# A change to a kernel

A Trainium2 kernel in raw Bass. Each change is traced through the code before it is run; then its result is given, and at the end why.

## The inputs

From the reference program:

~~~python
kernel_name = 'mk_flamingo_gated_d2_seqx_r4_350b77'
~~~

The reference program's inputs, by name, type and shape:

~~~text
x: float32 [8, 112, 256]
ctx_1024: float32 [8, 375, 256]
g_xattn: float32 [2]
g_ffn: float32 [2]
L0_xattn_gamma_x: float32 [256]
L0_xattn_beta_x: float32 [256]
L0_xattn_gamma_l: float32 [256]
L0_xattn_beta_l: float32 [256]
L0_xattn_Wq: float32 [256, 512]
L0_xattn_Wkv: float32 [256, 1024]
L0_xattn_Wo: float32 [512, 256]
L0_ffn_gate_w: float32 [256, 8]
L0_ffn_bias: float32 [8]
L0_ffn_up_w: float32 [8, 256, 1024]
L0_ffn_up_b: float32 [8, 1024]
L0_ffn_down_w: float32 [8, 1024, 256]
L0_ffn_down_b: float32 [8, 256]
L0_ffn_sw_up: float32 [256, 1024]
L0_ffn_sb_up: float32 [1024]
L0_ffn_sw_down: float32 [1024, 256]
L0_ffn_sb_down: float32 [256]
L1_xattn_Wq: float32 [256, 256]
L1_xattn_bq: float32 [256]
L1_xattn_Wk: float32 [256, 256]
L1_xattn_bk: float32 [256]
L1_xattn_Wv: float32 [256, 256]
L1_xattn_bv: float32 [256]
L1_xattn_Wo: float32 [256, 256]
L1_xattn_bo: float32 [256]
L1_ffn_sim_matrix: float32 [256, 16]
L1_ffn_gates: float32 [16]
L1_ffn_q_proj: float32 [16, 256, 64]
L1_ffn_k_proj: float32 [16, 256, 64]
L1_ffn_v_proj: float32 [16, 256, 64]
L1_ffn_o_proj: float32 [16, 64, 256]
~~~

## The kernel

This version passes the check below. Parts that the changes do not touch are left out, as marked.

~~~python
from contextlib import ExitStack
import numpy as np
import concourse.bass as bass
from concourse import mybir
F32 = mybir.dt.float32
F32R = mybir.dt.float32r
ALU = mybir.AluOpType
ACT = mybir.ActivationFunctionType
AX = mybir.AxisListType.X
P = 128
B, TQ, D = 8, 112, 256
TK = 375
TOK = B * TQ
KC = D // P
# ... lines 15 to 20 left out
FM = FF // P
# ... lines 22 to 24 left out
E1, DH2 = 16, 64
EPS = 1e-5
# ... lines 27 to 30 left out
def build(nc, a, out, xs, ys):
    ctx = ExitStack()
    with ctx:
        def sb(name, shape, dt=F32):
            return ctx.enter_context(nc.sbuf_tensor(name, shape, dt))
        def sem(name):
            return ctx.enter_context(nc.semaphore(name))
        ps = ctx.enter_context(nc.psum_tensor("ps", [P, 8, 512], F32))
# ... lines 39 to 45 left out
        ones = sb("ones", [P, P])
        mhalf = sb("mhalf", [P, 32])
        phalf = sb("phalf", [P, 32])
        x = sb("x", [TQ, B, D])
        xn = sb("xn", [TQ, B, D])
        xnT = sb("xnT", [P, KC, TOK])
        OT = sb("OT", [P, 4, TOK])
        gate = sb("gate", [P, 4])
        tgate = sb("tgate", [P, 4])
        affine = sb("affine", [P, 4, KC])
        st6 = sb("st6", [TQ, B, 6])
        mv = sb("mv", [TQ, B, 2])
        veps = sb("veps", [TQ, B])
        rstd = sb("rstd", [TQ, B])
# ... lines 60 to 62 left out
        wbuf0 = sb("wbuf0", [P, 2 * FM * D])
        acc = sb("acc", [TQ, B, D])
# ... lines 65 to 68 left out
        wT = sb("wT", [E0 + 1, TOK])
# ... lines 70 to 72 left out
        dnb = sb("dnb", [E0 + 1, D])
        before = sb("before", [TQ, TQ])
# ... lines 75 to 87 left out
        yo = sb("yo", [SLOT, 2, D])
        w1 = sb("w1", [P, 4, KC, D])
        b1 = sb("b1", [P, 2, KC])
        bv = sb("bv", [P, D])
        bo = sb("bo", [P, D])
        simm = sb("simm", [P, KC, E1])
        simsq = sb("simsq", [P, KC, E1])
        gates = sb("gates", [P, E1])
        sgate = sb("sgate", [P, E1])
        rw = sb("rw", [TQ, B, E1])
# ... lines 98 to 105 left out
        n2 = sb("n2", [TQ, B + E1])
        rn2 = sb("rn2", [TQ, B + E1])
# ... lines 108 to 111 left out
        def layout(start, *shapes):
            views, at = [], start
            for shape in shapes:
                n = int(np.prod(shape[1:]))
                names = " ".join("abcd"[:len(shape) - 1])
                v = arena[0:shape[0], at:at + n].rearrange(
                    f"p ({names}) -> p {names}", **dict(zip("abcd", shape[1:])))
                views.append(v)
                at += n
            assert at <= ARENA, at
            return views
        (wq, wkv, wo, cx_0, cx_1, hat_0, hat_1, kvin_0, kvin_1, kaug_0, kaug_1, v_0, v_1, qa_0, qa_1, probs, pT,
         ) = layout(0, [P, KC, H0, P], [P, KC, 1024], [P, 4, D], [CR, 3, D], [CR, 3, D],
                    [CR, 3, D], [CR, 3, D], [P, KC, NKP0], [P, KC, NKP0], [P, H0, NKP0], [P, H0, NKP0],
                    [KP0, 4, 512], [KP0, 4, 512], [P, H0, TQ], [P, H0, TQ], [TQ, 4, NKP0], [KP0, 4, 4 * TQ])
        cx, hat, kvin, kaug = (cx_0, cx_1), (hat_0, hat_1), (kvin_0, kvin_1), (kaug_0, kaug_1)
        v0, qaug = (v_0, v_1), (qa_0, qa_1)
        (kT, vc, vm_0, vm_1, qt, qm_1, probs1, pT1,
         ) = layout(0, [P, B, KC, TK], [CR, B, 3, D], [CR, 3, H1, 32], [CR, 3, H1, 32], [P, KC, TQ],
                    [P, H1, TQ], [TQ, 4, TK], [CR, 8, 3 * TQ])
        qm_0 = OT[:, 2:4, :].rearrange("p c q -> p (c q)").rearrange("p (h q) -> p h q", h=H1)
        vm, qm = (vm_0, vm_1), (qm_0, qm_1)
        NEAR = 5
        near = wbuf0[:, 0:NEAR * KC * TK].rearrange("p (b c k) -> p b c k", b=NEAR, c=KC)
# ... lines 136 to 145 stand in the diff
        sw_u = wbuf0[:, 0:FM * D].rearrange("p (c n) -> p c n", c=KC)
        sw_d = wbuf0[:, FM * D:2 * FM * D].rearrange("p (m n) -> p m n", m=FM)
        (got,) = layout(ARENA - 6144, [TQ, 2 * B, D])
        flat = OT[:, :, :].rearrange("p c q -> p (c q)")
        hs = flat[:, 0:16 * TQ].rearrange("p (k n) -> p k n", k=4)
        he = flat[:, 0:2048].rearrange("p (k m n) -> p k m n", k=2, m=FM)
        xg = flat[:, 2048:2816].rearrange("p (k n) -> p k n", k=3)
        xgT = flat[:, 2816:3328].rearrange("p (k c n) -> p k c n", k=2, c=KC)
        s_const, s_x, s_w0, s_small, s_w1, s_wF = (sem(n) for n in (
            "consts_loaded", "x_loaded", "w_l0_loaded", "small_loaded", "w_l1_loaded", "w_l1ffn_loaded"))
        s_cx = [sem("ctx_loaded_even"), sem("ctx_loaded_odd")]
        s_fill = sem("constants_made")
        s_seen = sem("waits_seen")
        s_tanh = sem("gates_tanh")
        s_stat, s_rstd, s_xn = sem("stats_done"), sem("rstd_done"), sem("xn_done")
        s_xt, s_xte = sem("xn_transposed"), sem("xnT_ready")
        s_op = sem("outproj_done")
        s_cst, s_cstat, s_crstd, s_hat, s_lat = (sem(n) for n in (
            "ctx_partial_stats", "ctx_stats", "ctx_rstd", "ctx_normed", "latents_in"))
        s_link_v, s_link_p, s_link_a = sem("vector_chain"), sem("pool_chain"), sem("scalar_chain")
        def ring(tag):
            return {n: sem(f"{tag}_{n}") for n in (
                "t1", "q", "k", "v", "t1e", "qe", "ke", "ve", "s", "max", "exp", "rinv",
                "norm", "pt", "pte", "pv", "ote")}
        L0, L1 = ring("l0"), ring("l1")
        s_qt = sem("l1_q_biased")
# ... lines 172 to 177 stand in the diff
        s_shw, s_wd = sem("shared_w_loaded"), sem("down_w_loaded")
        s_wu = [sem(f"up_w_loaded_{k}") for k in range(3)]
        s_up, s_gelu, s_down, s_acc = (sem(n) for n in ("sh_up", "sh_gelu", "sh_down", "sh_acc"))
        s_zero, s_mask, s_rank, s_idx, s_own = (sem(n) for n in (
            "slots_cleared", "chosen_mask", "ranks_counted", "slots_known", "tile_owner_known"))
        s_scat = sem("rows_scattered")
        s_xg = [sem(f"slot_rows_loaded_{k}") for k in range(3)]
        s_xgt, s_xgte = sem("slot_rows_transposed"), sem("slot_rowsT_ready")
        s_bt, s_wdc = sem("tile_bias_ready"), sem("tile_down_w_ready")
        s_eup, s_egelu, s_edown, s_ye = (sem(n) for n in ("e_up", "e_gelu", "e_down", "e_y_ready"))
        s_yst = [sem("y_stored_even"), sem("y_stored_odd")]
        s_mstat, s_mrstd, s_mnorm = sem("moe_pair_stats"), sem("moe_pair_rstd"), sem("rows_combined")
        s_near, s_far, s_kv, s_kve, s_vm = (sem(n) for n in (
            "ctxT_near_loaded", "ctxT_far_loaded", "kv_products", "kv_ready", "values_spread"))
        s_got = [sem(f"y_gathered_{b}") for b in range(B)]
        s_wt, s_wte = sem("wT_done"), sem("wT_ready")
        s_gsq, s_gmm, s_gpow, s_gz, s_gexp, s_grw = (sem(n) for n in (
            "squares_ready", "gating_products", "gating_norms", "gating_z", "gating_exp", "gating_ready"))
        s_gsum = sem("gating_sums")
        s_sge, s_sgz = sem("gates_exp"), sem("gates_loaded")
        (s_xb, s_m, s_mx, s_qkv, s_qk, s_qkTe, s_sc, s_scm, s_nm, s_ex, s_ri, s_p2, s_p2e, s_o, s_att, s_mixd, s_mt,
         s_mte) = (sem("f_" + n) for n in (
             "xb", "qkv_products", "mix_step", "qkv_ready", "qk_transposed", "qkT_ready", "scores", "masked", "max",
             "exp", "rinv", "p_transposed", "pT_ready", "o", "att", "mixed", "mix_transposed", "mixT_ready"))
        s_mixg = sem("f_group_used")
        s_out, s_y = sem("out_stored"), sem("y_ready")
        block = ctx.enter_context(nc.Block())
        @block.sync
        def _(sp):
# ... lines 207 to 219 left out
            small = [
# ... lines 221 to 229 left out
                (bv[:, :], a["bv"].rearrange("(a n) -> a n", a=1).broadcast_to([P, D])),
                (bo[:, :], a["bo"].rearrange("(a n) -> a n", a=1).broadcast_to([P, D])),
                (simm[:, :, :], a["sim"].rearrange("(c p) e -> p c e", p=P)),
                (gates[:, :], a["gates"].rearrange("(a n) -> a n", a=1).broadcast_to([P, E1])),
# ... lines 234 to 239 left out
            for k, name in enumerate(("w1q", "w1k", "w1v", "w1o")):
                sp.dma_start(w1[:, k], a[name].rearrange("(c p) n -> p c n", p=P)).then_inc(s_w1, 16)
# ... lines 242 to 246 left out
            for k in range(3):
                sp.dma_start(xs[k * B * TQ:(k + 1) * B * TQ, :].rearrange("(t p) d -> p t d", p=TQ), acc[:, :, :])\
                  .then_inc(s_zero, 16)
            sp.wait_ge(s_op, B)
# ... lines 251 to 294 left out
        def _(pool):
            pool.memset(ones[:, :], 1.0).then_inc(s_fill, 1)
            pool.memset(mhalf[:, :], -0.5).then_inc(s_fill, 1)
# ... lines 298 to 302 left out
            pool.memset(acc[:, :, :], 0.0).then_inc(s_fill, 1)
            pool.wait_ge(s_fill, N_FILL)
            chain = [0]
            def link(ins):
                chain[0] += 1
                ins.then_inc(s_link_p, 1)
                pool.wait_ge(s_link_p, chain[0])
            def tile_rstd(k):
                pool.wait_ge(s_stat, k + 1)
                link(pool.tensor_scalar(veps[:, :], mv[:, :, 1], EPS, None, ALU.add))
                pool.tensor_tensor(rstd[:, :], veps[:, :], mhalf[0:TQ, 0:B], ALU.pow).then_inc(s_rstd, 1)
            def ctx_norm(n, p, late=False):
                pool.wait_ge(s_cstat, n + 1)
                hold(pool, s_seen)
                pool.tensor_scalar(vepsc[:, :], mvc[:, :, 1], EPS, None, ALU.add).then_inc(s_crstd, 1)
                pool.wait_ge(s_crstd, 2 * n + 1)
                pool.tensor_tensor(rstdc[:, :], vepsc[:, :], mhalf[0:CR, 0:3], ALU.pow).then_inc(s_crstd, 1)
# ... lines 320 to 323 left out
                for t in range(3):
                    ins = pool.tensor_scalar(hat[p][:, t, :], cx[p][:, t, :], mvc[:, t, 0:1], rstdc[:, t:t + 1],
                                             ALU.subtract, ALU.mult)
                ins.then_inc(s_hat, 1)
            def latents(n, p):
                if positive(n - 1):
                    pool.wait_ge(L0["v"], (n - 1) * 4)
                pool.tensor_copy(kvin[p][:, :, TK:NK0], xnT[:, :, bass.ds(n * TQ, TQ)]).then_inc(s_lat, 1)
            ctx_norm(0, 0)
            tile_rstd(0)
            tile_rstd(1)
            pool.wait_ge(s_xte, B)
# ... lines 336 to 342 left out
            tile_rstd(2)
            pool.wait_ge(s_zero, 16 * 3)
            pool.wait_ge(s_idx, 1)
            for k in range(2):
                for b in range(B):
                    pool.indirect_dma_start(
                        out=xs, out_offset=bass.IndirectOffsetOnAxis(ap=sloti[:, k * B + b:k * B + b + 1], axis=0),
                        in_=xn[:, b, :], in_offset=None).then_inc(s_scat, 16)
# ... lines 351 to 358 left out
            def pair_rstd(k):
                pool.wait_ge(s_mstat, k + 1)
                link(pool.tensor_scalar(veps[:, 2 * k:2 * k + 2], mv[:, 2 * k:2 * k + 2, 1], EPS, None, ALU.add))
                pool.tensor_tensor(rstd[:, 2 * k:2 * k + 2], veps[:, 2 * k:2 * k + 2], mhalf[0:TQ, 0:2], ALU.pow)\
# ... lines 363 to 376 left out
            def spread(n):
                pool.wait_ge(s_kve, 4 * n + 4)
                if n == 0:
                    pool.wait_ge(s_fill, N_FILL + 2)
                if n >= 2:
                    pool.wait_ge(L1["pv"], (n - 1) * 4)
                src = vc[:, n].rearrange("p j (g o d) -> p j g o d", o=2, d=DH1)
                dst = vm[n % 2].rearrange("p j (g o) d -> p j g o d", o=2)
                bias = bv[0:CR, :].rearrange("p (g o d) -> p g o d", o=2, d=DH1)
                for j in range(3):
                    for o in (0, 1):
# ... lines 388 to 397 stand in the diff
                    pool.wait_ge(s_m, (n - 1) * 8)
                pool.tensor_copy(xb[p], xnT[:, :, bass.ds(n * TQ, TQ)]).then_inc(s_xb, 1)
            f_rows(0, 0)
            f_rows(1, 1)
            with pool.Fori(0, 3) as i:
                f_rows(i * 2 + 2, 0)
                f_rows(i * 2 + 3, 1)
        @block.scalar
        def _(act):
            def xnT_out(k, scale, bias):
                for t in range(B):
                    act.wait_ge(s_xt, k * B + t + 1)
                    for c in range(KC):
                        src = ps[:, t, c * TQ:(c + 1) * TQ]
                        dst = xnT[:, c, t * TQ:(t + 1) * TQ]
                        if scale is None:
                            ins = act.activation(dst, src, ACT.Copy)
                        else:
                            ins = act.activation(dst, src, ACT.Identity, scale=affine[:, scale, c:c + 1],
                                                 bias=affine[:, bias, c:c + 1])
                    ins.then_inc(s_xte, 1)
# ... lines 419 to 426 left out
            def l0_q(n, p):
                for k in range(2):
# ... lines 429 to 432 left out
                    act.activation(qaug[p][:, 4 * k:4 * k + 4, :].rearrange("p h q -> p (h q)"),
                                   ps[:, bank, 0:4 * TQ], ACT.Copy, scale=qsign[:, 0:1]).then_inc(L0["qe"], 1)
            def l0_v(n, p, j):
# ... lines 436 to 438 left out
                act.activation(v0[p][:, j, :], ps[0:KP0, L0_BANK["v", j], :], ACT.Copy).then_inc(L0["ve"], 1)
# ... lines 440 to 446 left out
            def l0_pt(g):
# ... lines 448 to 450 left out
                act.activation(pT[:, g % 4, :], ps[0:KP0, 2 + g % 2, 0:4 * TQ], ACT.Copy).then_inc(L0["pte"], 1)
            def l0_ot(n):
                act.wait_ge(L0["pv"], (n + 1) * H0 // 2)
                act.activation(OT[:, :, bass.ds(n * TQ, TQ)], ps[:, 4, 0:4 * TQ].rearrange("p (c q) -> p c q", c=4),
                               ACT.Copy).then_inc(L0["ote"], 1)
# ... lines 456 to 470 left out
            xnT_out(0, 2, 3)
# ... lines 472 to 480 left out
            act.activation(tgate[:, :], gate[:, :], ACT.Tanh).then_inc(s_tanh, 1)
            act.activation(sgate[:, :], gates[:, :], ACT.Exp, scale=-1.0).then_inc(s_sge, 1)
            xnT_out(1, None, None)
# ... lines 484 to 494 left out
            act.activation(wT[:, 0:4 * TQ], ps[0:E0 + 1, 7, 0:4 * TQ], ACT.Copy).then_inc(s_wte, 1)
            for u in range(FM, 2 * FM):
                sh_gelu(u)
                if u == FM + 2:
                    act.wait_ge(s_wt, 2)
                    act.activation(wT[:, 4 * TQ:], ps[0:E0 + 1, 7, 0:4 * TQ], ACT.Copy).then_inc(s_wte, 1)
# ... lines 501 to 510 left out
            def kv_out(n):
                for k in range(KC):
                    act.wait_ge(s_kv, 4 * n + k + 1)
                    act.activation(kT[:, n, k, :], ps[:, k, 0:TK], ACT.Identity, bias=b1[:, 1, k:k + 1]).then_inc(s_kve, 1)
                act.wait_ge(s_kv, 4 * n + 3)
                act.activation(vc[:, n, 0:2, :].rearrange("p j d -> p (j d)"), ps[0:CR, 2, :], ACT.Copy).then_inc(s_kve, 1)
                act.wait_ge(s_kv, 4 * n + 4)
                act.activation(vc[:, n, 2, :], ps[0:CR, 3, 0:D], ACT.Copy).then_inc(s_kve, 1)
            def rowsT_out(t):
# ... lines 520 to 525 stand in the diff
                    rowsT_out(t)
            def l1_exp(n, h):
                g = n * H1 + h
                act.wait_ge(L1["max"], g + 1)
                if positive(g - 3):
                    act.wait_ge(L1["pt"], g - 3)
                if h == 0 and n >= 2:
                    act.wait_ge(s_rall, n - 1)
                act.activation(probs1[:, h % 4, :], ps[0:TQ, h % 2, 0:TK], ACT.Exp, bias=negmax[0:TQ, h % 2:h % 2 + 1],
                               accum_out=rsum1[:, n % 2, HEADS[h]:HEADS[h] + 1]).then_inc(L1["exp"], 1)
            def l1_pt(g):
                act.wait_ge(L1["pt"], g + 1)
# ... lines 538 to 555 stand in the diff
                if step == 1:
                    act.wait_ge(s_qk, n + 1)
                    act.activation(qkT, ps[0:DH2, 4, 0:2 * TQ].rearrange("p (a q) -> p a q", a=2), ACT.Copy)\
                       .then_inc(s_qkTe, 1)
                if step == 2:
                    act.wait_ge(s_nm, n + 1)
                    act.activation(pr2, scm, ACT.Exp, bias=am[:, 0:1], accum_out=am[:, 1:2]).then_inc(s_ex, 1)
                if step == 4:
                    act.wait_ge(s_p2, n + 1)
                    act.activation(pT2, ps[0:TQ, 6, 0:TQ], ACT.Copy).then_inc(s_p2e, 1)
                if step == 7:
                    act.wait_ge(s_mt, n + 1)
                    act.activation(mixT[:, :, bass.ds(n * TQ, TQ)].rearrange("p (a k) q -> p a k q", a=2),
                                   ps[:, 4:6, 0:4 * TQ].rearrange("p a (k q) -> p a k q", k=4), ACT.Copy)\
# ... lines 570 to 574 left out
        def _(dve):
            chain = [0]
            def link(ins):
                chain[0] += 1
                ins.then_inc(s_link_v, 1)
                dve.wait_ge(s_link_v, chain[0])
            def ctx_stats(n, p):
                dve.wait_ge(s_cx[p], (n // 2 + 1) * 16 if isinstance(n, int) else n * 8 + (8 if p else 16))
                if positive(n):
                    dve.wait_ge(s_hat, n)
                for t in range(3):
                    ins = dve.bn_stats(st6c[:, t, :], cx[p][:, t, :])
# ... lines 587 to 589 left out
                for t in range(3):
                    ins = dve.bn_aggr(mvc[:, t, :], st6c[:, t, :])
                ins.then_inc(s_cstat, 1)
            def tile_stats(src):
                for t in range(B):
                    ins = dve.bn_stats(st6[:, t, :], src[:, t, :])
                link(ins)
                for t in range(B):
                    ins = dve.bn_aggr(mv[:, t, :], st6[:, t, :])
                ins.then_inc(s_stat, 1)
            def tile_norm(k, src, last=True):
                dve.wait_ge(s_rstd, k + 1)
                dve.wait_ge(s_stat, k + 1)
                for t in range(B):
                    ins = dve.tensor_scalar(xn[:, t, :], src[:, t, :], mv[:, t, 0:1], rstd[:, t:t + 1],
                                            ALU.subtract, ALU.mult)
                    if last:
                        ins.then_inc(s_xn, 1)
                if not last:
                    link(ins)
            def residual(k, g, bias):
                dve.wait_ge(s_tanh, 1)
                for t in range(B):
                    dve.wait_ge(s_op, k * B + t + 1)
                    src = ps[0:TQ, t, 0:D]
                    if bias is not None:
                        link(dve.tensor_tensor(xn[:, t, :], src, bias[0:TQ, :], ALU.add))
                        src = xn[:, t, :]
                    ins = dve.scalar_tensor_tensor(x[:, t, :], src, tgate[0:TQ, g:g + 1], x[:, t, :], ALU.mult, ALU.add)
                link(ins)
# ... lines 620 to 622 left out
            tile_stats(x)
            tile_norm(0, x, last=False)
            tile_stats(xn)
            tile_norm(1, xn)
            ctx_stats(1, 1)
            dve.wait_ge(s_const, 16 * N_CONST)
            def l0_k(n, p, m):
# ... lines 630 to 633 left out
                for half in (0, 1):
                    src = ps[64 * half:64 * half + 64, bank, 0:NK0]
                    h = 2 * m + half
                    dve.tensor_tensor(kaug[p][0:64, h, 0:NK0], src, cos_t[64 * half:64 * half + 64, :], ALU.mult)
                    ins = dve.tensor_tensor(kaug[p][64:128, h, 0:NK0], src, sin_t[64 * half:64 * half + 64, :], ALU.mult)
# ... lines 639 to 667 left out
            def bc(v, n):
                return v.unsqueeze(2).broadcast_to([v.shape[0], v.shape[1], n])
# ... lines 670 to 674 left out
            dve.tensor_tensor(rv(0), ps[0:TQ, 7, 0:B * E0].rearrange("p (t e) -> p t e", t=B),
                              bcm(gbias[0:TQ, :], B), ALU.add).then_inc(s_rz, 1)
# ... lines 677 to 690 left out
            dve.tensor_tensor(rt[:, 9, :], rt[:, 4, :], rt[:, 7, :], ALU.add).then_inc(s_mask, 1)
# ... lines 692 to 698 left out
            dve.tensor_tensor(wtok[:, :, 0:E0], rv(10), bc(rs1[:, 5, :], E0), ALU.mult).then_inc(s_route, 1)
# ... lines 700 to 709 left out
            link(dve.tensor_tensor(sv, rk[:, 0:B * E0].rearrange("p (t e) -> p t e", t=B), bcm(ex[:, 1, :], B), ALU.add))
            link(dve.tensor_tensor(rt[:, 5, :], rt[:, 4, :], slots[:, :], ALU.mult))
            link(dve.tensor_tensor(rt[:, 8, :], rt[:, 7, :], slots[:, :], ALU.mult))
            link(dve.tensor_reduce(slotf[:, 0:B], rv(5), AX, ALU.add))
            link(dve.tensor_reduce(slotf[:, B:], rv(8), AX, ALU.add))
            dve.tensor_copy(sloti[:, :], slotf[:, :]).then_inc(s_idx, 1)
            link(dve.tensor_tensor(own[:, :, :], bcm(ex[0:1, 2, :], NTILE), bc(firsts[:, :], E0), ALU.is_le))
            link(dve.tensor_reduce(ownf[:, 0:NTILE], own[:, :, :], AX, ALU.add))
            link(dve.tensor_scalar(ownf[:, 0:NTILE], ownf[:, 0:NTILE], float(E0 - 1), None, ALU.min))
            link(dve.tensor_scalar(ownf[:, NTILE:], ownf[:, 0:NTILE], float(FM), None, ALU.mult))
            dve.tensor_copy(owni[:, :], ownf[:, :]).then_inc(s_own, 1)
            dve.wait_ge(s_zero, 16 * 3)
            def sh_take(half):
                dve.wait_ge(s_down, (half + 1) * FM)
                for k in range(2):
                    t = 4 * half + 2 * k
                    dve.tensor_copy(acc[:, t:t + 2, :].rearrange("p t d -> p (t d)"), ps[0:TQ, 2 + 2 * half + k, :])\
# ... lines 727 to 739 left out
            def e_take(i):
# ... lines 741 to 743 left out
                dve.tensor_copy(yo[:, i % 2, :], ps[:, 4 + i % 2, 0:D]).then_inc(s_ye, 1)
# ... lines 745 to 760 left out
            def rows_norm(t):
                dve.wait_ge(s_mrstd, t // 2 + 1)
                dve.tensor_scalar(xn[:, t, :], x[:, t, :], mv[:, t, 0:1], rstd[:, t:t + 1], ALU.subtract, ALU.mult)\
                   .then_inc(s_xn, 1)
            for b in range(B):
                dve.wait_ge(s_got[b], 32)
                for k in range(2):
                    link(dve.scalar_tensor_tensor(acc[:, b, :], got[:, 2 * b + k, :], wtop[:, k, b:b + 1], acc[:, b, :],
                                                  ALU.mult, ALU.add))
                link(dve.tensor_reduce(rs1[:, 0, b:b + 1], acc[:, b, :], AX, ALU.max, apply_absolute_value=True))
                link(dve.tensor_scalar(rs1[:, 1, b:b + 1], rs1[:, 0, b:b + 1], 0.1, 1e-6, ALU.mult, ALU.add))
                link(dve.reciprocal(rs1[:, 2, b:b + 1], rs1[:, 1, b:b + 1]))
                link(dve.tensor_scalar(rs1[:, 3, b:b + 1], rs1[:, 2, b:b + 1], 0.1, tgate[0:TQ, 2:3], ALU.mult, ALU.mult))
                ins = dve.scalar_tensor_tensor(x[:, b, :], acc[:, b, :], rs1[:, 3, b:b + 1], x[:, b, :], ALU.mult, ALU.add)
                ins.then_inc(s_mnorm, 1)
                dve.wait_ge(s_mnorm, b + 1)
                link(dve.bn_stats(st6[:, b, :], x[:, b, :]))
                ins = dve.bn_aggr(mv[:, b, :], st6[:, b, :])
# ... lines 779 to 785 left out
            def l1_q(n, p):
                for c in range(KC):
                    dve.wait_ge(L1["q"], n * KC + c + 1)
                    if positive(n):
                        dve.wait_ge(L1["qe"], n * KC)
                    dve.tensor_scalar(qt[:, c, :], ps[:, 6 + c, 0:TQ], b1[:, 0, c:c + 1], 0.25,
                                      ALU.add, ALU.mult).then_inc(s_qt, 1)
                for c in range(KC):
                    dve.wait_ge(s_qt, n * KC + c + 1)
                    if c == 0 and positive(n - 1):
                        dve.wait_ge(L1["s"], (n - 1) * H1)
                    dve.tensor_tensor(qm[p][:, 8 * c:8 * c + 8, :], bcm(qt[:, c, :], 8), bc(headmask[:, :], TQ),
                                      ALU.mult).then_inc(L1["qe"], 1)
            def l1_pt(g):
                dve.wait_ge(L1["pt"], g + 1)
# ... lines 801 to 806 stand in the diff
                    dve.wait_ge(s_rT, n)
                dve.reciprocal(rinv1[:, :], rsum1[:, n % 2, :]).then_inc(s_rall, 1)
                dve.wait_ge(s_rall, n + 1)
                dve.tensor_copy(rwide[:, :, :], bc(rinv1[:, :], DH1)).then_inc(s_rw1, 1)
            def l1_ot(n):
                dve.wait_ge(L1["pv"], (n + 1) * 4)
                dve.wait_ge(s_rT, n + 1)
                dve.tensor_copy(rinvT[:, :], ps[:, 4, KC * TQ:2 * KC * TQ]).then_inc(s_rTe, 1)
                dve.wait_ge(s_rTe, n + 1)
                dve.tensor_tensor(OT[:, 0:KC, n * TQ:(n + 1) * TQ], ps[:, 4, 0:KC * TQ].rearrange("p (c q) -> p c q", c=KC),
                                  rinvT[:, :].rearrange("p (c q) -> p c q", c=KC), ALU.mult).then_inc(L1["ote"], 1)
            def l1_batch(n, p, nxt):
                for h in range(H1):
                    softmax_max(L1, n * H1 + h, h, TK)
                    if nxt and h == 4:
                        l1_q(n + 1, 1 - p)
                    if h % 2 and (h >= 3 or n):
                        l1_pt(n * H1 + h - 2)
                    if n and h == 1:
# ... lines 826 to 843 stand in the diff
            dve.wait_ge(s_gpow, 1)
            link(dve.tensor_scalar(n2[:, :], rn2[:, :], 1e-12, None, ALU.max))
# ... lines 846 to 853 stand in the diff
            first_largest(gv(0), E1, gv(4), gv(5), io16, gs[:, 0, :], None, gs[:, 1, :])
            link(dve.scalar_tensor_tensor(g1[:, 6, :], g1[:, 4, :], -8.0, g1[:, 0, :], ALU.mult, ALU.add))
            first_largest(gv(6), E1, gv(7), gv(8), io16, gs[:, 2, :], None, gs[:, 3, :])
            link(dve.tensor_tensor(g1[:, 9, :], g1[:, 4, :], g1[:, 7, :], ALU.add))
            link(dve.tensor_scalar(gs[:, 4, :], gs[:, 0, :], 0.0, None, ALU.is_le))
            link(dve.tensor_tensor(gv(9), gv(9), bc(gs[:, 4, :], E1), ALU.mult))
            link(dve.tensor_scalar(g1[:, 10, :], g1[:, 0, :], 0.0, None, ALU.is_gt))
            link(dve.tensor_tensor(g1[:, 9, :], g1[:, 9, :], g1[:, 10, :], ALU.add))
            link(dve.tensor_scalar(g1[:, 11, :], g1[:, 0, :], 0.0, None, ALU.max))
            link(dve.tensor_scalar(gs[:, 5, :], gs[:, 0, :], 0.0, None, ALU.max))
            dve.tensor_tensor(gv(1), gv(11), bc(gs[:, 5, :], E1), ALU.subtract).then_inc(s_gz, 1)
            dve.wait_ge(s_gexp, 1)
            link(dve.tensor_tensor(g1[:, 3, :], g1[:, 2, :], g1[:, 9, :], ALU.mult))
            link(dve.tensor_reduce(gs[:, 1, :], gv(3), AX, ALU.add))
            link(dve.reciprocal(gs[:, 2, :], gs[:, 1, :]))
            link(dve.tensor_tensor(rw[:, :, :], gv(3), bc(gs[:, 2, :], E1), ALU.mult))
            def rwe(n, e):
                return rw[:, bass.ds(n, 1), e:e + 1].rearrange("p a b -> p (a b)")
            def f_mix(n, p, g):
# ... lines 873 to 875 left out
                for o, m in ((0, mix0), (1, mix1)):
                    src = ps[0:TQ, g % 4, o * 192:o * 192 + 192]
                    if g == 0:
# ... lines 879 to 881 left out
                        ins = dve.tensor_scalar(m, src, rwe(n, o), None, ALU.mult)
                    else:
                        ins = dve.scalar_tensor_tensor(m, src, rwe(n, 2 * g + o), m, ALU.mult, ALU.add)
                ins.then_inc(s_mx, 1)
                if g == 7:
                    dve.wait_ge(s_mx, n * 8 + 8)
                    dve.tensor_tensor(qkv[:, p, :], mix0, mix1, ALU.add).then_inc(s_qkv, 1)
            def f_att(n, p, step):
                if step == 2:
                    dve.wait_ge(s_sc, n + 1)
                    dve.scalar_tensor_tensor(scm, ps[0:TQ, 5, 0:TQ], 0.125, causal[:, :], ALU.mult, ALU.add)\
                       .then_inc(s_scm, 1)
                    dve.wait_ge(s_scm, n + 1)
                    dve.tensor_reduce(am[:, 0:1], scm, AX, ALU.max, negate=True).then_inc(s_nm, 1)
# ... lines 896 to 898 left out
                if step == 5:
                    dve.wait_ge(s_o, n + 1)
                    dve.wait_ge(s_ri, n + 1)
                    dve.tensor_scalar(att, ps[0:TQ, 7, 0:DH2], am[:, 2:3], None, ALU.mult).then_inc(s_att, 1)
                    dve.wait_ge(s_att, n + 1)
                    dve.tensor_tensor(mixed, bcm(att, E1),
                                      bc(rw[:, bass.ds(n, 1), :].rearrange("p a e -> p (a e)"), DH2), ALU.mult)\
# ... lines 906 to 919 left out
            for t in range(B):
                dve.wait_ge(s_op, 2 * B + t + 1)
                dve.scalar_tensor_tensor(x[:, t, :], ps[0:TQ, t, 0:D], tgate[0:TQ, 3:4], x[:, t, :], ALU.mult, ALU.add)\
                   .then_inc(s_y, 1)
        @block.tensor
        def _(pe):
            def T(dst, src, k):
                return pe.transpose(dst, src, ident[0:k, 0:k])
            def xn_T(k, j):
                for t in range(B):
                    pe.wait_ge(s_xn, j * B + t + 1)
                    for c in range(KC):
                        ins = T(ps[:, t, c * TQ:(c + 1) * TQ], xn[:, t, c * P:(c + 1) * P], TQ)
                    ins.then_inc(s_xt, 1)
            pe.wait_ge(s_const, 16 * N_CONST)
            def l0_t1(n, p):
                pe.wait_ge(s_hat, n + 1)
                for c in range(KC):
                    l0_bank_free(n, "t1", c)
                    for t in range(3):
                        ins = T(ps[:, 5 + c, t * CR:(t + 1) * CR], hat[p][:, t, c * P:(c + 1) * P], CR)
# ... lines 941 to 984 left out
            def l0_pv(n, h):
                p, g = n % 2, n * H0 + h
                pe.wait_ge(L0["pte"], g + 2)
                if h == 0:
                    pe.wait_ge(L0["ve"], (n + 1) * 4)
                    if n:
                        pe.wait_ge(L0["ote"], n)
# ... lines 992 to 1018 left out
            pe.wait_ge(s_xte, B)
# ... lines 1020 to 1029 left out
            def out_proj(wt, src, chunks, start_bank=0):
                for t in range(B):
                    for c in range(chunks):
                        ins = pe.matmul(ps[0:TQ, t, 0:D], src[:, c, t * TQ:(t + 1) * TQ], wt[:, c, :],
                                        start=(c == 0), stop=(c == chunks - 1))
                    ins.then_inc(s_op, 1)
            pe.wait_ge(L0["ote"], B)
# ... lines 1037 to 1041 left out
            pe.wait_ge(s_xte, 2 * B)
# ... lines 1043 to 1140 left out
            def kv(n):
# ... lines 1142 to 1146 left out
                for k in range(KC):
                    if n:
                        pe.wait_ge(s_kve, 4 * n - 3 + k)
                    for c in range(KC):
                        ins = pe.matmul(ps[:, k, 0:TK], w1[:, 1, c, k * P:(k + 1) * P], src[:, c, :],
                                        start=(c == 0), stop=(c == KC - 1))
                    ins.then_inc(s_kv, 1)
                for j in range(3):
                    if n and j != 1:
                        pe.wait_ge(s_kve, 4 * n - 1 + j // 2)
                    for c in range(KC):
                        ins = pe.matmul(ps[0:CR, 2 + j // 2, (j % 2) * D:(j % 2) * D + D], src[:, c, j * CR:(j + 1) * CR],
                                        w1[:, 2, c, :], start=(c == 0 and j != 1), stop=(c == KC - 1),
# ... lines 1160 to 1162 left out
            def rows_T(t):
                pe.wait_ge(s_xn, 2 * B + t + 1)
                if t >= 2:
                    pe.wait_ge(s_xte, 2 * B + t - 1)
                for c in range(KC):
                    ins = T(ps[:, 4 + t % 2, c * TQ:(c + 1) * TQ], xn[:, t, c * P:(c + 1) * P], TQ)
                ins.then_inc(s_xt, 1)
            def l1_q(n):
                pe.wait_ge(s_xte, 2 * B + n + 1)
                for k in range(KC):
                    if n:
                        pe.wait_ge(s_qt, (n - 1) * KC + k + 1)
                    for c in range(KC):
                        ins = pe.matmul(ps[:, 6 + k, 0:TQ], w1[:, 0, c, k * P:(k + 1) * P],
                                        xnT[:, c, n * TQ:(n + 1) * TQ], start=(c == 0), stop=(c == KC - 1))
                    ins.then_inc(L1["q"], 1)
# ... lines 1179 to 1186 left out
            pe.wait_ge(s_xte, 3 * B)
            def l1_s(n, p, h):
                g = n * H1 + h
                if h == 0:
                    pe.wait_ge(L1["qe"], (n + 1) * KC)
                if positive(g - 1):
                    pe.wait_ge(L1["exp"], g - 1)
                pe.matmul(ps[0:TQ, h % 2, 0:TK], qm[p][:, HEADS[h], :], kT[:, n, HEADS[h] // 8, :], start=True, stop=True)\
                  .then_inc(L1["s"], 1)
            def l1_pt(g, h):
                pe.wait_ge(L1["exp"], g + 1)
                if g >= 2:
                    pe.wait_ge((s_pta, s_ptv)[g % 2], g // 2)
                for j in range(3):
                    ins = T(ps[0:CR, 2 + h % 2, j * TQ:(j + 1) * TQ], probs1[:, h % 4, j * CR:(j + 1) * CR], TQ)
                ins.then_inc(L1["pt"], 1)
            def l1_pv(n, k):
                pe.wait_ge(s_pta, n * 8 + 2 * k + 2)
                pe.wait_ge(s_ptv, n * 8 + 2 * k + 2)
                if k == 0:
                    pe.wait_ge(s_vm, n + 1)
                    if n:
                        pe.wait_ge(L1["ote"], n)
                col = (k // 2) * TQ
                for j in range(3):
                    for i in range(4):
                        g = n * H1 + 4 * k + i
                        ins = pe.matmul(ps[32 * i:32 * i + 32, 4, col:col + TQ], vm[n % 2][:, j, HEADS[4 * k + i], :],
# ... lines 1215 to 1220 stand in the diff
                    ins = T(ps[:, 4, (KC + c) * TQ:(KC + c + 1) * TQ],
                            rwide[:, 8 * c:8 * c + 8, :].rearrange("p h d -> p (h d)"), TQ)
                ins.then_inc(s_rT, 1)
# ... lines 1224 to 1231 stand in the diff
                        elif n:
                            l1_pv(n - 1, 3)
                            l1_rT(n - 1)
                    if h >= 2 or n:
                        l1_pt(n * H1 + h - 2, (h - 2) % 16)
            for n in range(B):
                l1_batch(n, n % 2, n + 1 < B)
            l1_pt(8 * H1 - 2, 14)
# ... lines 1240 to 1266 stand in the diff
                    ins = pe.matmul(ps[0:TQ, g % 4, 0:384], xb[p][:, c, :],
                                    wqkv[:, c, 2 * g:2 * g + 2, :].rearrange("p e n -> p (e n)"),
                                    start=(c == 0), stop=(c == KC - 1))
                ins.then_inc(s_m, 1)
            def f_att(n, p, step):
                if step == 1:
                    pe.wait_ge(s_qkv, n + 1)
# ... lines 1274 to 1276 left out
                    T(ps[0:DH2, 4, 0:TQ], qkv[:, p, 0:64], TQ)
                    T(ps[0:DH2, 4, TQ:2 * TQ], qkv[:, p, 64:128], TQ).then_inc(s_qk, 1)
                if step == 2:
                    pe.wait_ge(s_qkTe, n + 1)
                    pe.matmul(ps[0:TQ, 5, 0:TQ], qkT[:, 0, :], qkT[:, 1, :], start=True, stop=True).then_inc(s_sc, 1)
                if step == 4:
                    pe.wait_ge(s_ex, n + 1)
                    T(ps[0:TQ, 6, 0:TQ], pr2, TQ).then_inc(s_p2, 1)
                if step == 5:
                    pe.wait_ge(s_p2e, n + 1)
                    pe.matmul(ps[0:TQ, 7, 0:DH2], pT2, qkv[:, p, 128:192], start=True, stop=True).then_inc(s_o, 1)
                if step == 7:
                    pe.wait_ge(s_mixd, n + 1)
                    for k in range(8):
                        ins = T(ps[:, 4 + k // 4, (k % 4) * TQ:(k % 4 + 1) * TQ],
                                mixed[:, 2 * k:2 * k + 2, :].rearrange("p e d -> p (e d)"), TQ)
# ... lines 1293 to 1309 left out
            out_proj(wo1, mixT, 8)
# ... lines 1311 to 1318 left out
def constants():
# ... lines 1320 to 1323 left out
    c["cos"] = np.concatenate([np.cos(angle), np.ones((P, TQ), np.float32)], 1).astype(np.float32)
# ... lines 1325 to 1330 left out
    c["before"] = np.triu(np.ones((TQ, TQ), np.float32), 1)
    c["lower"] = np.tile((SLOT * np.tril(np.ones((E0, E0), np.float32), -1)).reshape(1, -1), (TQ, 1))
# ... lines 1333 to 1336 left out
def kernel(**inputs):
# ... lines 1338 to 1340 left out
    def chunks(v):
        return v.reshape(KC, P).T
    wq = i["L0_xattn_Wq"].reshape(D, H0, DH0)
    arrays = {
# ... lines 1345 to 1350 left out
        "upb": np.concatenate([i["L0_ffn_sb_up"], i["L0_ffn_up_b"].reshape(-1)]).reshape((E0 + 1) * FM, P).T,
        "sw_down": i["L0_ffn_sw_down"], "sb_down": i["L0_ffn_sb_down"],
        "w1q": i["L1_xattn_Wq"].T, "w1k": i["L1_xattn_Wk"].T, "w1v": i["L1_xattn_Wv"].T, "w1o": i["L1_xattn_Wo"].T,
        "bqk": np.concatenate([chunks(i["L1_xattn_" + n]) for n in ("bq", "bk")], 1), "bv": i["L1_xattn_bv"],
        "ctxT": i["ctx_1024"].transpose(0, 2, 1), "bo": i["L1_xattn_bo"], "sim": i["L1_ffn_sim_matrix"], "gates": i["L1_ffn_gates"],
        "wqkv": np.concatenate([i["L1_ffn_q_proj"], i["L1_ffn_k_proj"], i["L1_ffn_v_proj"]], 2).transpose(1, 0, 2),
        "o_proj": i["L1_ffn_o_proj"].reshape(E1 * DH2, D),
# ... lines 1358 to 1369 left out
~~~

## The check

Each version is built for the chip and then run in the instruction-level simulator with its race detector on. The run must end, and the outputs must be finite and agree with the reference within bounds. A version can fail by a data race, a semaphore race, a deadlock, NaN or inf, wrong values, a read of memory that it has not written, or a refusal by the build. The simulator fills memory that was never written with NaN and refuses most reads of bytes that still belong to an earlier tile. The race detector takes semaphore waits and drains, with what follows from them, as order. Queue order serves between TensorE's matmuls and transposes, except in the row-tile case below; on another engine it does not order a compute instruction's write after an earlier compute instruction's read, whatever the distance. It also counts as data races, when nothing orders them, two engines on one PSUM bank and 32-partition quadrant, reads included; two matmuls from different row tiles of one tiling mode into one bank and quadrant; and two Pool instructions in which different Q7 cores both read or both write the same 16 partitions, the cores being counted from each operand's start partition. A wait on an engine's compute instruction covers its earlier compute instructions. Most reads of SBUF or PSUM bytes last written under another tensor's name are refused, padding included.

## Change 1, to the kernel above

~~~diff
--- before.py
+++ after.py
@@ -136,10 +136,12 @@
         (far,) = layout(19024, [P, B - NEAR, KC, TK])
         (wqkv,) = layout(ARENA - 6144, [P, KC, E1, 3 * DH2])
         wo1 = wbuf0[:, 0:2048].rearrange("p (k n) -> p k n", k=E1 * DH2 // P)
-        (mixT, xsq, xb_0, xb_1, qkv, mix0, mix1, qkT, scm, pr2, pT2, att, mixed, g1,
-         ) = layout(0, [P, 8, TOK], [P, KC, TOK], [P, KC, TQ], [P, KC, TQ], [TQ, 2, 192], [TQ, 192], [TQ, 192],
-                    [DH2, 2, TQ], [TQ, TQ], [TQ, TQ], [TQ, TQ], [TQ, DH2], [TQ, E1, DH2], [TQ, 16, B * E1])
+        (mixT, xb_0, xb_1, qkv, mix0, mix1, qkT, scm, pr2, pT2, att, mixed,
+         ) = layout(0, [P, 8, TOK], [P, KC, TQ], [P, KC, TQ], [TQ, 2, 192], [TQ, 192], [TQ, 192],
+                    [DH2, 2, TQ], [TQ, TQ], [TQ, TQ], [TQ, TQ], [TQ, DH2], [TQ, E1, DH2])
         xb = (xb_0, xb_1)
+        g1 = acc[:, :, :].rearrange("p t d -> p (t d)").rearrange("p (k n) -> p k n", k=16)
+        xsq = wbuf0[:, 2048:2048 + KC * TOK].rearrange("p (c q) -> p c q", c=KC)
         (wd, wu_0, wu_1, wu_2, wdc_0, wdc_1) = layout(
             0, [P, E0, FM * D], [P, KC, FF], [P, KC, FF], [P, KC, FF], [P, FM, D], [P, FM, D])
         wu, wdc = (wu_0, wu_1, wu_2), (wdc_0, wdc_1)
@@ -172,6 +174,8 @@
         s_pta, s_ptv = sem("l1_pT_even_ready"), sem("l1_pT_odd_ready")
         s_rall, s_rw1, s_rT = sem("l1_sums_inverted"), sem("l1_inverses_spread"), sem("l1_inverses_transposed")
         s_rTe = sem("l1_inversesT_ready")
+        s_res1, s_stat1, s_rstd1, s_sq1, s_glog, s_glogd = (sem("l1_rows_" + n) for n in (
+            "added", "stats", "rstd", "squared", "gating_products", "gating_taken"))
         s_rlog = sem("router_logits")
         s_rexp, s_rz = sem("router_exp"), sem("router_z")
         s_route = sem("router_weights")
@@ -388,10 +392,18 @@
                         ins = pool.tensor_tensor(dst[:, j, :, o, 16 * o:16 * o + 16], src[:, j, :, o, :], bias[:, :, o, :],
                                                  ALU.add)
                 ins.then_inc(s_vm, 1)
-            for n in range(B):
-                spread(n)
-            tile_rstd(3)
-            pool.wait_ge(s_gsum, 1)
+            def rows_rstd1(n):
+                pool.wait_ge(s_stat1, n + 1)
+                link(pool.tensor_scalar(veps[:, n:n + 1], mv[:, n, 1:2], EPS, None, ALU.add))
+                pool.tensor_tensor(rstd[:, n:n + 1], veps[:, n:n + 1], mhalf[0:TQ, 0:1], ALU.pow).then_inc(s_rstd1, 1)
+            spread(0)
+            spread(1)
+            for n in range(1, B):
+                if n + 1 < B:
+                    spread(n + 1)
+                rows_rstd1(n - 1)
+            rows_rstd1(B - 1)
+            pool.wait_ge(s_glogd, B)
             pool.tensor_tensor(rn2[:, :], n2[:, :], phalf[0:TQ, 0:B + E1], ALU.pow).then_inc(s_gpow, 1)
             def f_rows(n, p):
                 if positive(n - 1):
@@ -520,6 +532,7 @@
                 act.wait_ge(s_xt, 2 * B + t + 1)
                 act.activation(xnT[:, :, t * TQ:(t + 1) * TQ], ps[:, 4 + t % 2, 0:KC * TQ].rearrange("p (c q) -> p c q", c=KC),
                                ACT.Copy).then_inc(s_xte, 1)
+            act.activation(simsq[:, :, :], simm[:, :, :], ACT.Square).then_inc(s_gsq, 1)
             for n in range(B):
                 kv_out(n)
                 for t in L1_ROWS[n]:
@@ -538,18 +551,24 @@
                 if g >= 8:
                     act.wait_ge(L1["pv"], g // 4 - 1)
                 act.activation(pT1[:, g % 8, :], ps[0:CR, 2, 0:3 * TQ], ACT.Copy).then_inc(s_pta, 1)
+            def l1_x(n):
+                act.wait_ge(s_xt, 3 * B + n + 1)
+                act.activation(xnT[:, :, n * TQ:(n + 1) * TQ], ps[:, 5, 0:KC * TQ].rearrange("p (c q) -> p c q", c=KC),
+                               ACT.Copy).then_inc(s_xte, 1)
+                act.wait_ge(s_xte, 3 * B + n + 1)
+                act.activation(xsq[:, :, n * TQ:(n + 1) * TQ], xnT[:, :, n * TQ:(n + 1) * TQ], ACT.Square)\
+                   .then_inc(s_sq1, 1)
             def l1_batch(n):
                 for h in range(H1):
                     l1_exp(n, h)
                     if h % 2 == 0 and (h >= 2 or n):
                         l1_pt(n * H1 + h - 2)
+                    if n and h == 14:
+                        l1_x(n - 1)
             for n in range(B):
                 l1_batch(n)
             l1_pt(8 * H1 - 2)
-            xnT_out(3, None, None)
-            act.wait_ge(s_xte, 4 * B)
-            act.activation(xsq, xnT[:, :, :], ACT.Square).then_inc(s_gsq, 1)
-            act.activation(simsq[:, :, :], simm[:, :, :], ACT.Square).then_inc(s_gsq, 1)
+            l1_x(7)
             act.wait_ge(s_gz, 1)
             act.activation(g1[:, 2, :], g1[:, 1, :], ACT.Exp).then_inc(s_gexp, 1)
             def f_att(n, p, step):
@@ -801,6 +820,24 @@
                 if g >= 8:
                     dve.wait_ge(L1["pv"], g // 4 - 1)
                 dve.tensor_copy(pT1[:, g % 8, :], ps[0:CR, 3, 0:3 * TQ]).then_inc(s_ptv, 1)
+            def l1_rows(n):
+                dve.wait_ge(s_op, B + n + 1)
+                link(dve.tensor_tensor(xn[:, n, :], ps[0:TQ, 5, 0:D], bo[0:TQ, :], ALU.add))
+                dve.scalar_tensor_tensor(x[:, n, :], xn[:, n, :], tgate[0:TQ, 1:2], x[:, n, :], ALU.mult, ALU.add)\
+                   .then_inc(s_res1, 1)
+                dve.wait_ge(s_res1, n + 1)
+                link(dve.bn_stats(st6[:, n, :], x[:, n, :]))
+                dve.bn_aggr(mv[:, n, :], st6[:, n, :]).then_inc(s_stat1, 1)
+            def l1_norm(n):
+                dve.wait_ge(s_rstd1, n + 1)
+                dve.tensor_scalar(xn[:, n, :], x[:, n, :], mv[:, n, 0:1], rstd[:, n:n + 1], ALU.subtract, ALU.mult)\
+                   .then_inc(s_xn, 1)
+            def l1_logits(n):
+                dve.wait_ge(s_glog, n + 1)
+                if n == 0:
+                    dve.tensor_copy(n2[:, B:], ps[0:TQ, 5, 32:32 + E1])
+                dve.tensor_copy(n2[:, n:n + 1], ps[0:TQ, 5, E1:E1 + 1])
+                dve.tensor_copy(g1[:, 0, n * E1:(n + 1) * E1], ps[0:TQ, 5, 0:E1]).then_inc(s_glogd, 1)
             def l1_sums(n):
                 dve.wait_ge(L1["exp"], (n + 1) * H1)
                 if n:
@@ -826,18 +863,22 @@
                         l1_sums(n - 1)
                     if n and h == 4:
                         l1_ot(n - 1)
+                    if n >= 2 and h == 2:
+                        l1_logits(n - 2)
+                    if n and h == 9:
+                        l1_rows(n - 1)
+                    if n and h == 12:
+                        l1_norm(n - 1)
             l1_q(0, 0)
             for n in range(B):
                 l1_batch(n, n % 2, n + 1 < B)
             l1_sums(7)
             l1_pt(8 * H1 - 1)
             l1_ot(7)
-            residual(1, 1, bo)
-            tile_stats(x)
-            tile_norm(3, x)
-            dve.wait_ge(s_gmm, 1)
-            link(dve.tensor_copy(n2[:, 0:B], ps[0:TQ, 1, 0:B]))
-            dve.tensor_copy(n2[:, B:], ps[0:TQ, 2, 0:E1]).then_inc(s_gsum, 1)
+            l1_logits(6)
+            l1_rows(7)
+            l1_norm(7)
+            l1_logits(7)
             dve.wait_ge(s_sge, 1)
             link(dve.tensor_scalar(sgate[:, :], sgate[:, :], 1.0, None, ALU.add))
             link(dve.reciprocal(gates[:, :], sgate[:, :]))
@@ -846,8 +887,8 @@
             link(dve.reciprocal(rn2[:, :], n2[:, :]))
             def gv(k):
                 return g1[:, k, :].rearrange("p (b e) -> p b e", b=B)
-            link(dve.tensor_tensor(gv(0), ps[0:TQ, 0, 0:B * E1].rearrange("p (b e) -> p b e", b=B),
-                                   bc(rn2[:, 0:B], E1), ALU.mult))
+            dve.wait_ge(s_glogd, B)
+            link(dve.tensor_tensor(gv(0), gv(0), bc(rn2[:, 0:B], E1), ALU.mult))
             link(dve.tensor_tensor(gv(0), gv(0), bcm(rn2[:, B:], B), ALU.mult))
             link(dve.tensor_tensor(gv(0), gv(0), bcm(gates[0:TQ, :], B), ALU.subtract))
             io16 = bcm(iota[0:TQ, :], B)
@@ -1215,6 +1256,33 @@
                                         pT1[:, g % 8, j * TQ:(j + 1) * TQ], start=(j == 0 and k % 2 == 0),
                                         stop=(j == 2 and k % 2 == 1), tile_position=(0, 32 * i))
                 ins.then_inc(L1["pv"], 1)
+            def l1_o(n):
+                pe.wait_ge(L1["ote"], n + 1)
+                if n:
+                    pe.wait_ge(s_glogd, n)
+                for c in range(KC):
+                    ins = pe.matmul(ps[0:TQ, 5, 0:D], OT[:, c, n * TQ:(n + 1) * TQ], w1[:, 3, c, :], start=(c == 0),
+                                    stop=(c == KC - 1))
+                ins.then_inc(s_op, 1)
+            def l1_x(n):
+                pe.wait_ge(s_xn, 3 * B + n + 1)
+                pe.wait_ge(s_res1, n + 1)
+                for c in range(KC):
+                    ins = T(ps[:, 5, c * TQ:(c + 1) * TQ], xn[:, n, c * P:(c + 1) * P], TQ)
+                ins.then_inc(s_xt, 1)
+            def l1_g(n):
+                pe.wait_ge(s_sq1, n + 1)
+                if n == 0:
+                    pe.wait_ge(s_gsq, 1)
+                    for c in range(KC):
+                        pe.matmul(ps[0:TQ, 5, 32:32 + E1], ones[:, 0:TQ], simsq[:, c, :], start=(c == 0), stop=(c == KC - 1))
+                for c in range(KC):
+                    pe.matmul(ps[0:TQ, 5, 0:E1], xnT[:, c, n * TQ:(n + 1) * TQ], simm[:, c, :], start=(c == 0),
+                              stop=(c == KC - 1))
+                for c in range(KC):
+                    ins = pe.matmul(ps[0:TQ, 5, E1:E1 + 1], xsq[:, c, n * TQ:(n + 1) * TQ], ones[:, 0:1], start=(c == 0),
+                                    stop=(c == KC - 1))
+                ins.then_inc(s_glog, 1)
             def l1_rT(n):
                 pe.wait_ge(s_rw1, n + 1)
                 for c in range(KC):
@@ -1224,8 +1292,14 @@
             def l1_batch(n, p, nxt):
                 for h in range(H1):
                     l1_s(n, p, h)
+                    if n >= 2 and h == 1:
+                        l1_g(n - 2)
                     if nxt and h == 4:
                         l1_q(n + 1)
+                    if n and h == 7:
+                        l1_o(n - 1)
+                    if n and h == 14:
+                        l1_x(n - 1)
                     if h % 4 == 2:
                         if h >= 6:
                             l1_pv(n, (h - 6) // 4)
@@ -1240,27 +1314,18 @@
             l1_pt(8 * H1 - 1, 15)
             l1_pv(7, 3)
             l1_rT(7)
+            l1_g(6)
+            l1_o(7)
+            pe.wait_ge(s_pta, 8 * B)
+            pe.wait_ge(s_ptv, 8 * B)
             pe.wait_ge(L1["ote"], B)
-            out_proj(w1[:, 3], OT, KC)
-            xn_T(3, 3)
-            pe.wait_ge(s_xte, 4 * B)
-            pe.wait_ge(s_gsq, 2)
-            for b in range(B):
-                for c in range(KC):
-                    pe.matmul(ps[0:TQ, 0, b * E1:(b + 1) * E1], xnT[:, c, b * TQ:(b + 1) * TQ], simm[:, c, :],
-                              start=(c == 0), stop=(c == KC - 1))
-                for c in range(KC):
-                    pe.matmul(ps[0:TQ, 1, b:b + 1], xsq[:, c, b * TQ:(b + 1) * TQ], ones[:, 0:1],
-                              start=(c == 0), stop=(c == KC - 1))
-            for c in range(KC):
-                ins = pe.matmul(ps[0:TQ, 2, 0:E1], ones[:, 0:TQ], simsq[:, c, :], start=(c == 0), stop=(c == KC - 1))
-            ins.then_inc(s_gmm, 1)
+            l1_x(7)
+            l1_g(7)
+            pe.wait_ge(s_glogd, B)
             pe.wait_ge(s_wF, 32)
             def f_qkv(n, p, g):
                 if g == 0:
                     pe.wait_ge(s_xb, n + 1)
-                    if isinstance(n, int) and n == 0:
-                        pe.wait_ge(s_gz, 1)
                 if positive(n * 8 + g - 3):
                     pe.wait_ge(s_mx, n * 8 + g - 3)
                 for c in range(KC):
~~~

### Trace

1. The hunks, in order.
 - Layout: `xsq` and `g1` leave the arena. `g1` becomes a view of `acc`, `xsq` becomes `wbuf0[:, 2048:...]`, and `xb` through `mixed` move down.
 - Six semaphores are added.
 - Pool: `tile_rstd(3)` becomes per-row `rows_rstd1`, interleaved with `spread`; the pow waits `s_glogd`.
 - ACT: `simsq` is made early; `l1_x` copies bank 5 to `xnT` and squares it.
 - DVE: `l1_rows`, `l1_norm` and `l1_logits` are added; the final block is removed; `gv(0)` is read in SBUF.
 - PE: `l1_o`, `l1_x` and `l1_g` use bank 5; the tail is rewritten and the `s_gz` wait dropped.

2. Sizes. `hs` and `he` fix FM=8 (2·8·128=2048), so `wbuf0` is 4096 wide. `xsq` takes 2048+2·896=3840, which fits. `wo1` ends at 2048, so the two are disjoint. `acc` is 8·256=2048 wide, and 16 rows of 128 fill it exactly. The new layout is smaller than the old. With B=8, H1=16 and TQ=112, a transpose pair takes 224 of bank 5's 512 columns.

3. Old contents. Does `xsq` overwrite `near` (columns 0 to 3750) while kv still reads it? ACT's `l1_x(0)` waits `s_xt` 25, which follows all of PE's kv work, so those reads are done. Does `g1` overwrite a live `acc`? Its last readers are the combining DVE steps, followed by `dve.wait_ge(s_mnorm, b + 1)`; the DMAs from it are covered by `dve.wait_ge(s_zero, 16 * 3)`. Both views keep their tensor's own name. Each slice of `xsq` and of `g1[:, 0]` is written before its reader.

4. Moved arena views. kT covers 0 to 6000 and vc 6000 to 12144; `xb_0` is now 7168 to 7392, inside vc. Pool writes it in `f_rows` after `pool.wait_ge(s_glogd, B)`. The last vc read is `spread(7)`, signalled on `s_vm`, on which PE waits before pv(7,0); that leads through `ote`, `s_op`, `s_glog` and `s_glogd` back to Pool. The later views up to 10032 are written only after `s_xb`. `mixT` over kT is written still later.

5. Bank 5, one trip, n=1 rows. PE `l1_o(1)` waits `s_glogd` 1, so DVE has finished row 0's logits. DVE `l1_rows(1)` waits `s_op` 8+2=10. PE `l1_x(1)` waits `s_xn` 26 and `s_res1` 2, after the DVE read. ACT waits `s_xt` 26, copies, waits `s_xte` 26, squares, and increments `s_sq1` to 2. PE `l1_g(1)` waits `s_sq1` 2, after ACT's read. DVE waits `s_glog` 2. Every hand-over has a wait. For row 0, `pe.wait_ge(s_xte, 3 * B)` covers the last `rows_T` reader of bank 5. No other printed L1 routine uses this bank: scores are in 0 and 1, pT in 2 and 3, pv and rT in 4, q in 6 and 7.

6. Accumulation in bank 5. Do the starts in `l1_g` destroy sums? The PSUM page of the Trainium skill says first_mm clears bits, not data, over the bank. Each group here is finished before the next begins: columns 32 to 47, then 0 to 15, then 16. The data stays, so the n==0 copy of 32:48 reads the finished value, and `l1_o(1)` waits for that row's `s_glogd`.

7. Deadlock, batch 2. PE h=1: `l1_g(0)` needs `s_sq1` 1, from ACT batch 1 at h=14, whose source is PE batch 1 at h=14. DVE h=2: `l1_logits(0)`. DVE h=4: `l1_ot(1)`, needing pv(1,3) and rT(1) from PE h=2. PE h=7: `l1_o(1)` needs `ote` 2 and `s_glogd` 1, both from DVE h≤4. DVE h=9: rows(1). Pool: `spread(3)` needs pv 8, done at PE h=2, then `rows_rstd1(1)`. DVE h=12: norm(1). PE h=14: `l1_x(1)`. When PE waits at h=14 it has issued s(14), and DVE needs only earlier products to reach h=12. ACT at h=14 first wants PE's pt for h=12, issued just after `l1_x`; PE's pv(2,2) then needs ACT pT of h=10 and DVE pT of h=11, neither behind ACT's `l1_x`. No cycle appears.

8. First and last trips. Batch 1 has o(0), rows(0), norm(0) and x(0), with no g; `spread(2)` waits pv 4 from h=2. Tail: PE g(6), o(7), x(7), g(7); DVE ot(7), logits(6), rows(7), norm(7), logits(7); ACT `l1_x(7)`; Pool `rows_rstd1(7)`. g(6) needs `s_sq1` 7 from ACT batch 7, and o(7) needs `s_glogd` 7 from logits(6). The orders agree.

9. Counters. `s_op` goes 8 to 16, as the final `2 * B + t + 1` expects. `s_xn`, `s_xt` and `s_xte` go 24 to 32. Each still has one incrementing engine, in order. `s_gsq` now reaches 1 and PE asks for 1. The printed waits on `s_gsum` and `s_gmm` left with their increments.

10. Same-engine hazards. `l1_norm(n)` overwrites `xn[:, n]`, which the residual read; `dve.wait_ge(s_res1, n + 1)` closes that. bn_stats is linked before bn_aggr. Is `rstd[:, n]` rewritten while rows_norm reads it? The chain `s_xn` to PE, `s_op`, DVE, `s_stat1`, Pool orders it. On Pool the veps write is linked before the pow, and all its small operands start at partition 0. xn reads by `rows_T` precede `s_op` on PE. ACT overwrites xnT column n after `l1_q(n)`, which ran one batch earlier on PE.

11. Operands not loaded in the printed part. `simm` sits in `small`; ACT now squares it earlier, just before `kv_out` reads `b1`. The deciding wait on the small loads is among left-out lines; ACT's earlier reads of `gates`, from the same list, make a missing wait unlikely. Similarly `w1[:, 3]` shares `s_w1`, whose four loads must all be in before kv can soundly use one.

12. Dropped `s_gz` wait. It protected bank 0's logits, now copied to `g1`. f_qkv writes banks 0 to 3 after `s_pta` 64 and `s_ptv` 64, which follow every exp; bank 4 is closed by `ote`, bank 5 by `s_glogd`. The gating reads `g1` after `dve.wait_ge(s_glogd, B)`, and the pow reads `n2` after the same count, whose increment follows the n2 copies on DVE. Arithmetic and scale are unchanged.

13. Forecast. No printed access lacks an order. The riskiest is the four-way reuse of bank 5, closed by `pe.wait_ge(s_glogd, n)`, `s_res1`/`s_xn` and `s_sq1`. The residual doubt is the unseen load wait before `simsq`. A pass is expected.

Verdict before the run: it passes the check (chance of passing: 83 in 100).

### Result

The version passed the check.

## Why change 1 passed

A near version failed with a data race:

~~~text
PsumBankConflict: PSUM bank conflict (core 0): PE WRITE(ps) and the earlier DVE READ(ps) both use PSUM bank 5, partitions 0-31, and nothing orders them: the earlier instruction is DVE instruction #942 and engine PE is only synchronized with DVE instructions through #940.
Prior Instruction I-5041 : DVE TensorCopy out=[dt.float32@acc_set+96:[[2048, 112], [1, 16]]] in=[dt.float32@ps_set+2560:[[4096, 112], [1, 16]]]  update:S[l1_rows_gating_taken]++1
[cut]
~~~

From that version to this one:

~~~diff
--- before.py
+++ after.py
@@ -1259,8 +1259,6 @@
             def l1_o(n):
                 pe.wait_ge(L1["ote"], n + 1)
-                if n >= 2:
-                    pe.wait_ge(s_glogd, n - 1)
-                elif n:
-                    pe.wait_ge(s_xte, 3 * B + n)
+                if n:
+                    pe.wait_ge(s_glogd, n)
                 for c in range(KC):
                     ins = pe.matmul(ps[0:TQ, 5, 0:D], OT[:, c, n * TQ:(n + 1) * TQ], w1[:, 3, c, :], start=(c == 0),
~~~

The tightest spot is row 7's output projection, which rewrites PSUM bank 5 while DVE may still be reading row 6's gating logits from it. In the batches `ote` happens to cover this. DVE runs `l1_logits(n - 2)` at h 2 and `l1_ot(n - 1)` at h 4, so the `ote` that `l1_o` awaits lies after the previous row's logits. After the loop the order turns round: `l1_ot(7)`, then `l1_logits(6)`. `pe.wait_ge(L1["ote"], n + 1)` with n = 7 then says nothing about the logits, and `pe.wait_ge(s_glogd, n)`, here 7, is what orders them.

The near version waited `n - 1`, that is 6, covering logits only through row 5. Its message fits: the DVE read writes `acc_set+96`, and 96/16 = 6, so it is `l1_logits(6)`; `ps_set+2560` is bank 5 (5·512). The PE write is likely `l1_o(7)`, as its instruction is cut. PE knew DVE through #940, likely `l1_ot(7)`'s final multiply, while the read is #942.

The deciding rule is the check's: two engines on one bank and quadrant need a wait. The Trainium skill's PSUM page likewise treats bank × quadrant as the unit to guard. The other bank 5 hand-overs within a row are closed by `s_op`, `s_res1`, `s_xn`, `s_xt`, `s_sq1` and `s_glog`.

The trace in hindsight. Steps 5 and 8 decided it: step 5 by following bank 5 through each wait, step 8 by setting down "DVE ot(7), logits(6)" and "o(7) needs `s_glogd` 7". Neither remarks that `ote` 8 alone would not cover that read.

Step 10 is false in "which ran one batch earlier": `l1_x(n)` runs in batch n + 1 and `l1_q(n)` in batch n − 1, two earlier; row 7 is overwritten in the tail, its q made in batch 6. The order claimed still holds. Step 7's "issued just after `l1_x`" skips `l1_pv(2, 2)`, which PE calls between `l1_x` and the pt for h=12; that pv's needs are as given, and the finding of no cycle stands.

Step 11 rested on left-out load waits, and step 2's FM = 8 on `he` with an unprinted slot width of 128 (`hs` does not name FM). The pass settles the load doubt for the simulator; no chip run is shown.

To carry over. When a software pipeline shares one PSUM bank among stages, compare the order of calls in its tail with that in the loop: a wait that covers a read by issue order in the loop may come before that read in the tail.
